# A change to a kernel

A Trainium2 kernel in raw Bass. Each change is traced through the code before it is run; then its result is given, and at the end why.

## The inputs

From the reference program:

~~~python
kernel_name = 'mk_conv_attn_hybrid_d2_conv_nhwc128_a3e8ec'
~~~

The reference program's inputs, by name, type and shape:

~~~text
x: float32 [8, 56, 56, 128]
L0_conv_w_in: float32 [128, 128]
L0_conv_b_in: float32 [128]
L0_conv_dw_w: float32 [128, 1, 3, 3]
L0_conv_dw_b: float32 [128]
L0_conv_bn_g: float32 [128]
L0_conv_bn_b: float32 [128]
L0_conv_bn_m: float32 [128]
L0_conv_bn_v: float32 [128]
L0_conv_w_off: float32 [128, 72]
L0_conv_b_off: float32 [72]
L0_conv_w_msk: float32 [128, 36]
L0_conv_b_msk: float32 [36]
L0_conv_w_out: float32 [128, 128]
L0_conv_b_out: float32 [128]
L0_conv_ln1_g: float32 [128]
L0_conv_ln1_b: float32 [128]
L0_conv_w_fc1: float32 [128, 512]
L0_conv_b_fc1: float32 [512]
L0_conv_w_fc2: float32 [512, 128]
L0_conv_b_fc2: float32 [128]
L0_conv_ln2_g: float32 [128]
L0_conv_ln2_b: float32 [128]
L0_conv_gamma1: float32 [128]
L0_conv_gamma2: float32 [128]
L1_attn_Wq: float32 [128, 128]
L1_attn_Wk: float32 [128, 128]
L1_attn_Wv: float32 [128, 128]
L1_ffn_router_w: float32 [128, 8]
L1_ffn_router_b: float32 [8]
L1_ffn_expert_w: float32 [8, 128, 128]
L1_ffn_expert_b: float32 [8, 128]
~~~

## The kernel

This version passes the check below. Parts that the changes do not touch are left out, as marked.

~~~python
from contextlib import ExitStack
import concourse.bass as bass
from concourse import mybir
F32 = mybir.dt.float32
I32 = mybir.dt.int32
U32 = mybir.dt.uint32
ALU = mybir.AluOpType
ACT = mybir.ActivationFunctionType
AX = mybir.AxisListType
C = 128
IMG = 56
PAD = IMG + 2
TOK = IMG * IMG
ROWS = 8
CH = ROWS * IMG
NJ = IMG // ROWS
TT = 112
NT = CH // TT
G = 4
CG = C // G
P9 = 9
GP = G * P9
CORNERS = 4
# ... lines 24 to 29 stand in the diff
PRIMED = 16
RING = 4
HID = 4 * C
NH = HID // C
NE = 8
NEG = -1.0e30
PT_BANKS = (6, 3)
FC1_BANKS = (6, 3)
K_BANK = 6
ROUTE_BANK = 3
# ... lines 40 to 42 left out
class Steps:
    def __init__(self, eng, sem):
        self.eng, self.sem, self.n = eng, sem, 0
    def did(self, ins):
        ins.then_inc(self.sem, 1)
        self.n += 1
        return ins
    def wait(self):
        self.eng.wait_ge(self.sem, self.n)
    def restart(self):
        self.wait()
        self.eng.sem_clear(self.sem)
        self.n = 0
def per_parity(j):
    return (NJ + 1) // 2 if j % 2 == 0 else NJ // 2
def build(nc, x, w, consts, out):
    N = x.shape[0]
    NTOK = N * TOK
    TILES = NTOK // 128
# ... lines 62 to 65 left out
    table = nc.dram_tensor("column_table", (TABLES * POS * G * PAD, 2 * CG), F32).ap()
    idx_d = nc.dram_tensor("corner_index", (NTOK, GP), U32).ap()
    wts_d = nc.dram_tensor("corner_weight", (NTOK, GP * CORNERS), F32).ap()
    tok_d = nc.dram_tensor("tokens", (NTOK, C), F32).ap()
    ctx = ExitStack()
    def sb(name, shape, dt=F32):
        return ctx.enter_context(nc.sbuf_tensor(name, shape, dt))
    def sem(name):
        return ctx.enter_context(nc.semaphore(name))
    with ctx:
        bank = [ctx.enter_context(nc.psum_tensor(f"bank{i}", [128, 512], F32)) for i in range(8)]
        ident = sb("ident", [128, 128])
        diag = sb("diag", [C, P9, C])
        w_in = sb("w_in", [C, C])
        w_om = sb("w_om", [C, 3 * GP])
        w_out = sb("w_out", [C, C])
        w_fc1 = sb("w_fc1", [C, HID])
        w_fc2 = sb("w_fc2", [C, NH, C])
        b_fc1 = sb("b_fc1", [C, NH])
        wq = sb("wq", [C, C])
        wk = sb("wk", [C, C])
        wv = sb("wv", [C, C])
# ... lines 88 to 95 stand in the diff
        ln_a = sb("ln_a", [128, 2, C])
        ln_c = sb("ln_c", [128, 2, C])
        b_rt = sb("b_rt", [TT, NE])
        b_om = sb("b_om", [TT, 3 * GP])
        grid = sb("grid", [TT, 2, NT, GP])
        gidx = sb("gidx", [TT, NT * GP])
        ioff = sb("ioff", [TT, N])
        causal = sb("causal", [TT, 3 * TT + CH])
        lower = sb("lower", [TT, NE * NE])
        xin = sb("xin", [TT, 2, NT, C])
        xpad = sb("xpad", [C, PAD, PAD])
        xflat = sb("xflat", [C, 2, CH])
        proj = sb("proj", [TT, 2, NT, C])
        hT = sb("hT", [C, 2, CH])
# ... lines 110 to 115 stand in the diff
        yT = sb("yT", [128, 128])
        z = sb("z", [128, BLK, C])
        x1 = sb("x1", [128, BLK, C])
        st = sb("st", [128, BLK, 6])
        mv = sb("mv", [128, BLK, 2])
        nwt = sb("nwt", [128, 6, BLK])
# ... lines 122 to 142 left out
        arena = sb("arena", [128, 14 * NT * GP + 3 * NT * G + 2 * (NE + 1) * C])
        S = arena[0:TT, 0:NJ * CH].rearrange("p (c n) -> p c n", c=NJ)
        ng = NT * GP
        pos, above, low, frac, my = (
            arena[0:TT, 2 * ng * k:2 * ng * (k + 1)].rearrange("p (a e) -> p a e", a=2) for k in range(5))
        rnd = arena[0:TT, 10 * ng:12 * ng].bitcast(I32).rearrange("p (a e) -> p a e", a=2)
        spot = arena[0:TT, 12 * ng:13 * ng]
        msk = arena[0:TT, 13 * ng:14 * ng]
        mred = arena[0:TT, 14 * ng:14 * ng + 3 * NT * G].rearrange("p (a e) -> p a e", a=3)
        hid = arena[:, 0:NH * 512].rearrange("p (m n) -> p m n", m=NH)
        x1T = arena[:, NH * 512:NH * 512 + BLK * 128]
        gamma = arena[:, 0:2 * C].rearrange("p (k c) -> p k c", k=2)
        x1s = arena[:, NH * 512 + BLK * 128:NH * 512 + 2 * BLK * 128].rearrange("p (k c) -> p k c", k=BLK)
        picked = arena[0:TT, 14 * ng + 3 * NT * G:].rearrange("p (b e c) -> p b e c", b=2, c=C)
        wts_p = bank[WTS_BANK][:, 0:GP * CORNERS]
        zeros = v[0:PAD, 0:2, :].rearrange("p g d -> p (g d)")
        cst_in = sem("cst_in")
        border_out = sem("border_out")
        x_in = [sem(f"x_in{i}") for i in range(2)]
        table_out = [sem(f"table_out{i}") for i in range(2)]
        iw_out = [sem(f"iw_out{i}") for i in range(2)]
# ... lines 164 to 170 stand in the diff
        tok_in = [sem(f"tok_in{i}") for i in range(2)]
        o_out = sem("o_out")
        zeroed = sem("zeroed")
        pad_zeroed = sem("pad_zeroed")
        consts_made = sem("consts_made")
        f_turned = sem("f_turned")
        f_padded = sem("f_padded")
# ... lines 178 to 180 left out
        f_convolved = sem("f_convolved")
        f_hidden = sem("f_hidden")
        f_logits = sem("f_logits")
        f_logits_read = sem("f_logits_read")
        f_mask_shifted = sem("f_mask_shifted")
        f_mask_exp = sem("f_mask_exp")
        f_iw_made = sem("f_iw_made")
# ... lines 188 to 231 left out
        experts_read = sem("experts_read")
        o_made = sem("o_made")
# ... lines 234 to 240 stand in the diff
        idx_ch = idx_d.rearrange("(n j t p) e -> n j p t e", n=N, j=NJ, t=NT)
        wts_ch = wts_d.rearrange("(n j t p) e -> n j p t e", n=N, j=NJ, t=NT)
        idx_t = idx_d.rearrange("(t p) e -> t p e", p=128)
        wts_t = wts_d.rearrange("(t p) e -> t p e", p=128)
        x_slot = x_tok.rearrange("(s k p) c -> s p k c", k=BLK, p=128)
# ... lines 246 to 257 stand in the diff
                eng.sem_inc(x_, FIRST)
        def units(i, j, q):
# ... lines 260 to 262 left out
        def units_of(par, i, j, q):
# ... lines 264 to 272 left out
        def timeline(eng, first_image, tile, attention, experts_front, mlp):
            def attended(p, a):
                return 2 * p + a // NJ, a % NJ
            def slots(p):
                fixed = isinstance(p, int)
                for n in range(SLOTS2):
# ... lines 279 to 291 left out
                                      s, i * NJ + j if att else 0)
                    last = fixed and p == PAIRS - 1 and n == SLOTS2 - 1
# ... lines 294 to 300 stand in the diff
            with eng.Fori(1, PAIRS - 1) as p:
# ... lines 302 to 306 left out
                experts_front((i, j), None, None, SLOTS, i * NJ + j)
# ... lines 308 to 367 stand in the diff
                    for half in range(2):
# ... lines 369 to 381 stand in the diff
                    .get(j, (i, ()))
# ... lines 383 to 414 stand in the diff
                    sp.sem_inc(passed, 1)
                    sp.wait_ge(iw_out[par], PRIMED + (i + 1) * (32 * per_parity(par)))
                    sp.sem_inc(passed, 1)
            def ring_load(p, t):
                r = (p * PAIR_TILES + t) % RING
                sp.wait_ge(ring_free, p * PAIR_TILES + t + 1)
                sp.sem_inc(passed, 1)
                if not (isinstance(p, int) and p * PAIR_TILES + t == 0):
                    sp.wait_ge(iw_in, (p * PAIR_TILES + t) * 32)
                    sp.sem_inc(passed, 1)
                sp.dma_start(idx_r[:, bass.ds(r, 1)].rearrange("p o e -> p (o e)"), idx_t[p * PAIR_TILES + t])\
                    .then_inc(iw_in, 16)
                sp.dma_start(wts_r[:, bass.ds(r, 1)].rearrange("p o e -> p (o e)"), wts_t[p * PAIR_TILES + t])\
                    .then_inc(iw_in, 16)
            def tile(p, n, k):
                t = n * BLK + k + RING
                if isinstance(p, int) and p * PAIR_TILES + t >= TILES:
# ... lines 432 to 438 stand in the diff
                    image_ready(2 * p + 2)
                ring_load(p, t)
# ... lines 441 to 444 left out
            def mlp(s, n, last, fronts, n_att, between):
# ... lines 446 to 448 left out
                sp.sem_inc(passed, 1)
                sp.dma_start(tok_slot[s], z[:, :, :]).then_inc(tok_out, 16)
                if not last:
                    sp.dma_start(x1[:, :, :], x_slot[s + 1]).then_inc(xb_in, 16)
                sp.wait_ge(tok_out, PRIMED + s * 16 + 16)
                sp.sem_inc(passed, 1)
                for h in range(2):
                    if not (isinstance(s, int) and s == 0):
                        sp.wait_ge(t1_made, FIRST + s * (2 * NT) + NT * (h - 1))
                        sp.sem_inc(passed, 1)
                    sp.dma_start(tin[:, h], tok_pair[s, h]).then_inc(tok_in[h], 16)
            def experts_front(unit, ahead, third, s, n_att):
# ... lines 461 to 464 left out
                if unit:
                    i, j = unit
                    sp.wait_ge(o_made, FIRST + i * NJ + j + 1)
                    sp.sem_inc(passed, 1)
                    sp.dma_start(out_ch[i, j], o[:, :, :]).then_inc(o_out, 16)
            timeline(sp, first_image, tile, attention, experts_front, mlp)
# ... lines 471 to 478 stand in the diff
                    pool.sem_inc(tile_begun, 1)
                    for e in range(GP):
                        pool.indirect_dma_start(
                            ring[:, r, e * CORNERS:(e + 1) * CORNERS, :].rearrange("p s c -> p (s c)"), None,
                            source, bass.IndirectOffsetOnAxis(ap=idx_r[:, r, e:e + 1], axis=0),
                        ).then_inc(gathered[r], 16)
                        if e == 5:
                            if r:
                                pool.wait_ge(gathered[r - 1], q * (16 * GP) + 16 * GP)
# ... lines 488 to 502 stand in the diff
                    turned_tile(p * PAIR_TILES + n * BLK + k - 1)
# ... lines 504 to 579 left out
            def keep_turned(i, c):
                act.wait_ge(f_turned, FIRST + i * NJ + c + 1)
                act.activation(xpad[:, 1 + ROWS * c:1 + ROWS * (c + 1), 1:1 + IMG],
                               bank[1][:, 0:CH].rearrange("c (h w) -> c h w", w=IMG), ACT.Copy)\
                    .then_inc(f_padded, 1)
# ... lines 585 to 590 stand in the diff
                    fi, fj = 2 * p + f // NJ, f % NJ
                    for c in turned_in(fi, fj):
                        if c == 0:
# ... lines 594 to 603 stand in the diff
                    act.wait_ge(xm_turned, FIRST + g + 1)
                    act.activation(xnT[:, :], bank[0][:, 0:CH], ACT.Copy).then_inc(xmT_kept, 1)
# ... lines 606 to 613 stand in the diff
                    act.wait_ge(gate_made, FIRST + g + 1)
                    for m in range(2 * NT):
                        t, half = m // 2, m % 2
                        if m == 2:
                            act.wait_ge(gate_turned, FIRST + g + 1)
                            act.activation(gT[:, :], bank[0][0:NE, 0:CH], ACT.Copy).then_inc(gT_kept, 1)
# ... lines 620 to 626 left out
                        ins.then_inc(picked_made, 1)
            timeline(act, first_image, tile, attention, experts_front, mlp)
        @block.vector
        def _(dve):
# ... lines 631 to 634 left out
            def rsqrt(val, n, p, eps, scratch):
                ve, half, y_, a_, b_ = (scratch[0:p, k, 0:n] for k in range(5))
                step.did(dve.tensor_scalar(ve, val, eps, None, ALU.add))
                step.wait()
                step.did(dve.tensor_scalar(half, ve, -0.5, None, ALU.mult))
                step.did(dve.tensor_scalar(seed[0:p, 0:n], ve.bitcast(I32), -0.5, MAGIC, ALU.mult, ALU.add))
                step.wait()
                cur = seed[0:p, 0:n].bitcast(F32)
                for _ in range(3):
                    step.did(dve.tensor_tensor(a_, cur, cur, ALU.mult))
                    step.wait()
                    step.did(dve.tensor_tensor(b_, a_, half, ALU.mult))
                    step.wait()
                    step.did(dve.scalar_tensor_tensor(y_, b_, 1.5, cur, ALU.add, ALU.mult))
                    step.wait()
                    cur = y_
                return y_
            def layer_norm(src, dst, n, p, eps):
# ... lines 653 to 658 left out
                r = rsqrt(mv[0:p, 0:n, 1], n, p, eps, nwt)
                for k in range(n - 1):
                    step.did(dve.tensor_scalar(dst[:, k, :], src[:, k, :], mv[0:p, k, 0:1], r[:, k:k + 1],
# ... lines 662 to 691 stand in the diff
            def multiply(p, n, k):
                t = p * PAIR_TILES + n * BLK + k
                r = t % RING
# ... lines 695 to 701 left out
            def sum_up(p, n, k):
                t = p * PAIR_TILES + n * BLK + k
                dve.wait_ge(weighted, FIRST + t + 1)
                dve.sem_inc(dve_passed, 1)
# ... lines 706 to 757 left out
            def attention(i, j, h, s, fronts, first, second):
# ... lines 759 to 789 left out
                for q in range(NT):
# ... lines 791 to 807 left out
                    dve.scalar_tensor_tensor(t1[:, q, :], bank[1][0:TT, 0:C], rinv[:, 1:2], tin[:, h, q, :],
                                             ALU.mult, ALU.add).then_inc(t1_made, 1)
# ... lines 810 to 813 left out
                step.restart()
            def flatten(i, c):
                dve.wait_ge(f_padded, FIRST + i * NJ + c + 1)
                dve.wait_ge(f_projected, FIRST + i * NJ + max(c - 1, 0))
                dve.tensor_copy(xflat[:, c % 2].rearrange("c (t r w) -> c r t w", t=NT, w=IMG),
                                xpad[:, 1 + ROWS * c:1 + ROWS * (c + 1), 1:1 + IMG]
# ... lines 820 to 836 stand in the diff
                dve.wait_ge(f_logits, FIRST + i * NJ + j + 1)
                for a in range(2):
                    step.did(dve.tensor_tensor(pos[:, a].rearrange("p (t e) -> p t e", t=NT),
                                               lt[:, :, a * GP:(a + 1) * GP], grid[:, a], ALU.add))
                dve.tensor_tensor(msk.rearrange("p (t e) -> p t e", t=NT), lt[:, :, 2 * GP:3 * GP],
                                  b_om[:, 2 * GP:].unsqueeze(1).broadcast_to([TT, NT, GP]), ALU.add)\
                    .then_inc(f_logits_read, 1)
                step.wait()
                dve.wait_ge(f_logits_read, FIRST + i * NJ + j + 1)
                step.did(dve.tensor_reduce(mred[:, 0], by_group, AX.X, ALU.max))
                step.did(dve.tensor_scalar(pos[:, 1], pos[:, 1], float(ROWS * j), None, ALU.add))
                step.wait()
                dve.tensor_tensor(by_group, by_group, mred[:, 0].unsqueeze(2).broadcast_to([TT, NT * G, P9]),
                                  ALU.subtract).then_inc(f_mask_shifted, 1)
                step.did(dve.tensor_scalar(pos, pos, 0.0, float(IMG + 1), ALU.max, ALU.min))
                step.wait()
                step.did(dve.tensor_copy(rnd, pos))
                step.wait()
                step.did(dve.tensor_tensor(above, rnd, pos, ALU.is_gt))
                step.wait()
                step.did(dve.tensor_tensor(low, rnd, above, ALU.subtract))
                step.wait()
                step.did(dve.tensor_scalar(low, low, float(IMG), None, ALU.min))
                step.wait()
                step.did(dve.tensor_tensor(frac, pos, low, ALU.subtract))
                step.did(dve.scalar_tensor_tensor(spot, low[:, 1], float(G * PAD), low[:, 0], ALU.mult, ALU.add))
                step.wait()
                step.did(dve.scalar_tensor_tensor(spot, spot, 1.0, gidx[:, :], ALU.mult, ALU.add))
                step.wait()
                dve.wait_ge(iw_out[j % 2], PRIMED + (i * per_parity(j) + j // 2) * 32)
                step.did(dve.tensor_scalar(idx_s[:, j % 2], spot, ioff[:, bass.ds(i, 1)], None, ALU.add))
            def front_weights(i, j):
                by_group = msk.rearrange("p (g e) -> p g e", e=P9)
                dve.wait_ge(f_mask_exp, FIRST + i * NJ + j + 1)
                step.did(dve.tensor_reduce(mred[:, 1], by_group, AX.X, ALU.add))
                step.wait()
                step.did(dve.reciprocal(mred[:, 2], mred[:, 1]))
                step.wait()
                step.did(dve.tensor_tensor(by_group, by_group,
                                           mred[:, 2].unsqueeze(2).broadcast_to([TT, NT * G, P9]), ALU.mult))
                step.wait()
                step.did(dve.tensor_tensor(my[:, 1], msk, frac[:, 1], ALU.mult))
                step.wait()
                step.did(dve.tensor_tensor(my[:, 0], msk, my[:, 1], ALU.subtract))
                step.wait()
                corner = wts_s[:, j % 2].rearrange("p (e x y) -> p y x e", y=2, x=2)
                for dy in range(2):
                    step.did(dve.tensor_tensor(corner[:, dy, 1], my[:, dy], frac[:, 0], ALU.mult))
                step.wait()
                for dy in range(2):
                    step.did(dve.tensor_tensor(corner[:, dy, 0], my[:, dy], corner[:, dy, 1], ALU.subtract))
                step.restart()
                dve.sem_inc(f_iw_made, 1)
# ... lines 890 to 939 left out
            def experts_front(unit, ahead, third, s, n_att):
# ... lines 941 to 965 left out
                step.restart()
            timeline(dve, first_image, tile, attention, experts_front, mlp)
        @block.tensor
        def _(pe):
# ... lines 970 to 976 stand in the diff
                    p, f = PAIRS, 0
# ... lines 978 to 984 left out
            def project(t, k):
                pe.wait_ge(y_made, FIRST + t + 1)
                pe.wait_ge(z_kept, FIRST + t)
                pe.transpose(bank[7][:, 0:128], y[:, k % 2], ident[:, :]).then_inc(y_turned, 1)
                pe.wait_ge(yT_kept, FIRST + t + 1)
                pe.matmul(bank[7][:, 128:128 + C], yT[:, :], w_out[:, :], start=True, stop=True).then_inc(z_made, 1)
# ... lines 991 to 1012 left out
            def attention(i, j, h, s, fronts, first, second):
# ... lines 1014 to 1046 left out
                for q in range(NT):
# ... lines 1048 to 1050 left out
                    for c in range(j + 1):
# ... lines 1052 to 1058 left out
                        for t in range(NT):
                            ins = pe.matmul(bank[1][0:TT, 0:C], pT[:, c % 2, t], v[:, NT * c + t],
                                            start=(c == 0 and t == 0), stop=(c == j and t == NT - 1))
                        ins.then_inc(pv_made, 1)
# ... lines 1063 to 1072 stand in the diff
                pe.wait_ge(f_proj_kept, FIRST + i * NJ + c)
                for t in range(NT):
                    ins = pe.matmul(bank[3][0:TT, t * C:(t + 1) * C], xflat[:, c % 2, t * TT:(t + 1) * TT],
# ... lines 1076 to 1087 stand in the diff
                    fi, fj = 2 * p + f // NJ, f % NJ
                    banks_left(ahead, s, n_att)
# ... lines 1090 to 1093 left out
                if ahead:
                    for c in turned_in(fi, fj):
                        pe.wait_ge(f_hidden, FIRST + fi * NJ + fj)
                        turn_x(fi, c)
                    if isinstance(fi, int) and fi == 0:
                        pe.wait_ge(f_padded, FIRST + NJ)
                    elif turned_in(fi, fj):
# ... lines 1101 to 1112 stand in the diff
                        pe.wait_ge(f_logits_read, FIRST + fi * NJ + fj)
                    for t in range(NT):
                        ins = pe.transpose(bank[0][:, t * TT:(t + 1) * TT], xn[:, t, :], ident[0:TT, 0:TT])
                    ins.then_inc(xm_turned, 1)
                if ahead:
                    for c in turned_in(fi, fj):
                        project_x(fi, c)
# ... lines 1120 to 1130 stand in the diff
                    return
                if ahead and turned_in(fi, fj):
                    pe.wait_ge(f_proj_kept, FIRST + fi * NJ + min(fj + 2, NJ))
                for t in range(NT):
                    ins = pe.matmul(bank[ROUTE_BANK][0:TT, t * NE:(t + 1) * NE], xnT[:, t * TT:(t + 1) * TT], w_rt[:, :],
                                    start=True, stop=True)
                ins.then_inc(route_made, 1)
# ... lines 1138 to 1166 left out
def shape_constants(n_images):
# ... lines 1168 to 1170 left out
    grid = np.zeros((TT, 2, NT, GP), np.float32)
    grid[:, 0] = (p % IMG)[:, None, None] + (e % P9 // 3)[None, None, :]
    grid[:, 1] = (p // IMG)[:, None, None] + 2 * np.arange(NT)[None, :, None] + (e % P9 % 3)[None, None, :]
    gidx = np.tile((e // P9 * PAD).astype(np.float32), (TT, NT))
    ioff = np.tile((np.arange(n_images) % TABLES * POS * G * PAD).astype(np.float32), (TT, 1))
    causal = np.where(np.arange(3 * TT + CH)[None, :] <= p[:, None] + 3 * TT, 0.0, NEG).astype(np.float32)
    lower = np.tile(np.tril(np.ones((NE, NE), np.float32), -1).reshape(1, -1), (TT, 1))
    return {"ident": np.eye(128, dtype=np.float32), "grid": grid.reshape(TT, -1), "gidx": gidx, "ioff": ioff,
            "causal": causal, "lower": lower}
def kernel(**inputs):
    import numpy as np
    import concourse.bacc as bacc
    from concourse.bass_utils import run_bass_kernel_spmd
    nc = bacc.Bacc("TRN2", target_bir_lowering=False, num_devices=1)
# ... lines 1185 to 1190 stand in the diff
           for k, a in given.items()}
    out = nc.dram_tensor("out_0", arrays["x"].shape, F32, kind="ExternalOutput").ap()
    build(nc, aps["x"], aps, {k: aps["const_" + k] for k in consts}, out)
    r = run_bass_kernel_spmd(nc, [{"in_" + k: a for k, a in given.items()}], core_ids=[0])
    return r.results[0]["out_0"]
~~~

## The check

Each version is built for the chip and then run in the instruction-level simulator with its race detector on. The run must end, and the outputs must be finite and agree with the reference within bounds. A version can fail by a data race, a semaphore race, a deadlock, NaN or inf, wrong values, a read of memory that it has not written, or a refusal by the build. The simulator fills memory that was never written with NaN and refuses most reads of bytes that still belong to an earlier tile.

## Change 1, to the kernel above

~~~diff
--- before.py
+++ after.py
@@ -24,6 +24,7 @@
 POS = IMG + 1
 BLK = 7
 SLOTS2 = 7
+CONV_AFTER = 2
 TABLES = 3
 LEAD = 8
 FIRST = 1
@@ -88,8 +89,8 @@
         w_rt = sb("w_rt", [C, NE])
         w_ex = sb("w_ex", [C, NE, C])
         b_ex = sb("b_ex", [NE, C])
-        cols = sb("cols", [C, 16])
-        dw = sb("dw", [C, P9])
+        cols = sb("cols", [C, 5 + P9])
+        fold = sb("fold", [C, 3])
         b_in = sb("b_in", [TT, C])
         b_out = sb("b_out", [128, C])
         b_fc2 = sb("b_fc2", [128, C])
@@ -110,6 +111,10 @@
         idx_s = sb("idx_s", [TT, 2, NT * GP], U32)
         wts_s = sb("wts_s", [TT, 2, NT * GP * CORNERS])
         ring = sb("ring", [128, RING, GP * CORNERS, CG])
+        x0 = ring[0:TT].rearrange("p r e c -> p (r e c)")[:, 0:NJ * NT * C]\
+            .rearrange("p (j t c) -> p j t c", j=NJ, c=C)
+        proj0 = ring[0:TT].rearrange("p r e c -> p (r e c)")[:, NJ * NT * C:2 * NJ * NT * C]\
+            .rearrange("p (j t c) -> p j t c", j=NJ, c=C)
         idx_r = sb("idx_r", [128, RING, GP], U32)
         wts_r = sb("wts_r", [128, RING, GP * CORNERS])
         y = sb("y", [128, 2, C])
@@ -164,7 +169,13 @@
         iw_in = sem("iw_in")
         passed = sem("passed")
         table_zeroed = sem("table_zeroed")
-        first_in = sem("first_in")
+        x0_in = [sem(f"x0_in{j}") for j in range(NJ)]
+        ident_in = sem("ident_in")
+        w_in_in = sem("w_in_in")
+        b_in_in = sem("b_in_in")
+        cols_in = sem("cols_in")
+        w_om_in = sem("w_om_in")
+        b_om_in = sem("b_om_in")
         gathered = [sem(f"gathered{i}") for i in range(RING)]
         xb_in = sem("xb_in")
         tok_out = sem("tok_out")
@@ -234,7 +245,7 @@
         dve_steps = sem("dve_steps")
         dve_passed = sem("dve_passed")
         SC, SH, TMP = 0, 1, 2
-        BG, BB, BM, BV, DB = 4, 5, 6, 7, 8
+        BV, BG, BB, BM, DB, DW = range(6)
         table_v = table.rearrange("(n y g x) (b d) -> n y g x b d", n=TABLES, y=POS, g=G, x=PAD, b=2)
         x_ch = x.rearrange("n (j t r) w c -> n j (r w) t c", j=NJ, t=NT, r=2)
         x_tok = x.rearrange("n h w c -> (n h w) c")
@@ -246,12 +257,15 @@
         tok_slot = tok_d.rearrange("(s k p) c -> s p k c", k=BLK, p=128)
         tok_pair = tok_d.rearrange("(s h t p) c -> s h p t c", h=2, t=NT, p=TT)
         out_ch = out.rearrange("n h w c -> (n h w) c").rearrange("(n j t p) c -> n j p t c", n=N, j=NJ, t=NT)
-        def column(v_):
-            return v_.rearrange("(p a) -> p a", a=1)
         NCONST = [0]
-        other_places = table.rearrange("(n y g x) d -> n y (g x d)", n=TABLES, y=POS, g=G, x=PAD)[1:]\
-            .rearrange("n y (x k) -> x (n y) k", x=PAD)
-        ZERO_STORES = NJ - 1
+        BORDERS = 4
+        def zero_borders(eng, n, count):
+            for y0, below in ((0, 0), (POS - 1, 1)):
+                eng.dma_start(table_v[n, y0, :, 1:1 + IMG, below].rearrange("g x d -> x g d"),
+                              zeros[0:IMG, 0:G * CG].rearrange("p (g d) -> p g d", g=G)).then_inc(count, 16)
+            for x_ in (0, PAD - 1):
+                eng.dma_start(table_v[n, :, :, x_].rearrange("y g b d -> y g (b d)"),
+                              zeros[0:POS, :].rearrange("p (g d) -> p g d", g=G)).then_inc(count, 16)
         STORES = 16 * CORNERS
         def primed(eng, sems):
             for x_ in sems:
@@ -294,7 +308,7 @@
                     mlp(s, n, last, (p, fronts[1] + 1), i * NJ + j + 1 if att else 0,
                         None if last else (p, n, BLK))
             first_image()
-            for f in range(LEAD):
+            for f in range(1, LEAD):
                 experts_front(None, (0, f), None, 0, 0)
             tile(0, 0, 0)
             slots(0)
@@ -308,60 +322,21 @@
         block = ctx.enter_context(nc.Block())
         @block.sync
         def _(sp):
-            def const(dst, src, count=None):
-                sp.dma_start(dst, src).then_inc(cst_in if count is None else count, 16)
-                if count is None:
-                    NCONST[0] += 1
-            with nc.allow_non_contiguous_dma("constants"):
-                for col, name in ((BV, "bn_v"), (BG, "bn_g"), (BB, "bn_b"), (BM, "bn_m"), (DB, "dw_b")):
-                    const(cols[:, col:col + 1], column(w[name]), first_in)
-                const(dw[:, :], w["dw_w"].rearrange("c a h w -> c (a h w)"), first_in)
-                const(ident[:, :], consts["ident"], first_in)
-                sp.dma_start(xin[:, 0], x_ch[0, 0]).then_inc(x_in[0], 16)
-                sp.dma_start(xin[:, 1], x_ch[0, 1]).then_inc(x_in[1], 16)
-                const(w_in[:, :], w["w_in"])
-                off_v = w["w_off"].rearrange("c (e a) -> c a e", a=2)
-                boff_v = w["b_off"].partition_broadcast(TT).rearrange("p (e a) -> p a e", a=2)
-                for a in range(2):
-                    const(w_om[:, a * GP:(a + 1) * GP], off_v[:, a, :])
-                    const(b_om[:, a * GP:(a + 1) * GP], boff_v[:, a, :])
-                const(w_om[:, 2 * GP:], w["w_msk"])
-                const(b_om[:, 2 * GP:], w["b_msk"].partition_broadcast(TT))
-                const(b_in[:, :], w["b_in"].partition_broadcast(TT))
-                const(grid[:, :, :, :], consts["grid"].rearrange("p (a t e) -> p a t e", a=2, t=NT))
-                const(ioff[:, :], consts["ioff"])
-                const(w_out[:, :], w["w_out"])
-                const(w_fc1[:, :], w["w_fc1"])
-                const(w_fc2[:, :, :], w["w_fc2"].rearrange("(m p) c -> p m c", p=C))
-                const(b_fc1[:, :], w["b_fc1"].rearrange("(m p) -> p m", p=C))
-                const(wq[:, :], w["Wq"])
-                const(wk[:, :], w["Wk"])
-                const(wv[:, :], w["Wv"])
-                const(w_rt[:, :], w["router_w"])
-                const(w_ex[:, :, :], w["expert_w"].rearrange("e d c -> d e c"))
-                const(b_ex[:, :], w["expert_b"])
-                for k, (g_, a_, c_) in enumerate((("gamma1", "ln1_g", "ln1_b"), ("gamma2", "ln2_g", "ln2_b"))):
-                    const(gamma[:, k, :], w[g_].partition_broadcast(128))
-                    const(ln_a[:, k, :], w[a_].partition_broadcast(128))
-                    const(ln_c[:, k, :], w[c_].partition_broadcast(128))
-                const(causal[:, :], consts["causal"])
-                const(lower[:, :], consts["lower"], iw_out[0])
-                const(b_rt[:, :], w["router_b"].partition_broadcast(TT), iw_out[1])
-                const(b_out[:, :], w["b_out"].partition_broadcast(128), tok_out)
-                const(b_fc2[:, :], w["b_fc2"].partition_broadcast(128), o_out)
+            sp.dma_start(x0[:, 0], x_ch[0, 0]).then_inc(x0_in[0], 16)
+            sp.dma_start(ident[:, :], consts["ident"]).then_inc(ident_in, 16)
+            sp.dma_start(w_in[:, :], w["w_in"]).then_inc(w_in_in, 16)
+            sp.dma_start(x0[:, 1], x_ch[0, 1]).then_inc(x0_in[1], 16)
+            sp.dma_start(b_in[:, :], w["b_in"].partition_broadcast(TT)).then_inc(b_in_in, 16)
+            for c in range(2, NJ):
+                sp.dma_start(x0[:, c], x_ch[0, c]).then_inc(x0_in[c], 16)
             sp.wait_ge(zeroed, 1)
-            for y0, below in ((0, 0), (POS - 1, 1)):
-                sp.dma_start(table_v[0, y0, :, 1:1 + IMG, below].rearrange("g x d -> x g d"),
-                             zeros[0:IMG, 0:G * CG].rearrange("p (g d) -> p g d", g=G)).then_inc(border_out, 16)
-            for x0 in (0, PAD - 1):
-                sp.dma_start(table_v[0, :, :, x0].rearrange("y g b d -> y g (b d)"),
-                             zeros[0:POS, :].rearrange("p (g d) -> p g d", g=G)).then_inc(border_out, 16)
-            sp.wait_ge(border_out, 16 * 4)
+            zero_borders(sp, 0, border_out)
             def load_x(i, c):
                 sp.wait_ge(f_turned, FIRST + i * NJ + max(c - 1, 0))
                 sp.sem_inc(passed, 1)
                 sp.dma_start(xin[:, c % 2], x_ch[i, c]).then_inc(x_in[c % 2], 16)
             def fill_table(i, c):
+                source = proj0[:, c] if isinstance(i, int) and i == 0 else proj[:, c % 2]
                 sp.wait_ge(f_proj_kept, FIRST + i * NJ + c + 1)
                 sp.sem_inc(passed, 1)
                 for below in range(2):
@@ -369,13 +344,24 @@
                         y0 = ROWS * c + 1 - below + half * NT
                         sp.dma_start(table_v[i % TABLES, y0:y0 + NT, :, 1:1 + IMG, below]
                                      .rearrange("t g x d -> x (t g) d"),
-                                     proj[half * IMG:(half + 1) * IMG, c % 2].rearrange("p t (g d) -> p (t g) d", g=G))\
+                                     source[half * IMG:(half + 1) * IMG].rearrange("p t (g d) -> p (t g) d", g=G))\
                             .then_inc(table_out[c % 2], 16)
+            def store_corners(i, j):
+                sp.wait_ge(f_iw_made, FIRST + i * NJ + j + 1)
+                sp.sem_inc(passed, 1)
+                sp.dma_start(idx_ch[i, j], idx_s[:, j % 2].rearrange("p (t e) -> p t e", t=NT))\
+                    .then_inc(iw_out[j % 2], 16)
+                sp.dma_start(wts_ch[i, j], wts_s[:, j % 2].rearrange("p (t e) -> p t e", t=NT))\
+                    .then_inc(iw_out[j % 2], 16)
             def first_image():
                 for c in range(NJ):
-                    if c + 2 < NJ:
-                        load_x(0, c + 2)
+                    if c == NJ - 2:
+                        store_corners(0, 0)
                     fill_table(0, c)
+                sp.wait_ge(iw_out[0], PRIMED + 32)
+                for r in range(3):
+                    ring_load(0, r)
+                sp.dma_start(x1[:, :, :], x_slot[0]).then_inc(xb_in, 16)
             def front(p, f):
                 i, j = 2 * p + f // NJ, f % NJ
                 i1, fresh = {0: (i, (2, 3)), 1: (i, (4,)), 2: (i, (5,)), 3: (i, (6,)), 5: (i + 1, (0, 1))}\
@@ -383,32 +369,12 @@
                 if not (isinstance(i1, int) and (i1 == 0 or i1 >= N)):
                     for c in fresh:
                         load_x(i1, c)
-                if isinstance(i, int) and i == 1 and j == 0:
-                    sp.wait_ge(table_zeroed, 16 * ZERO_STORES)
                 for c in turned_in(i, j):
                     fill_table(i, c)
-                if isinstance(i, int) and i == 0 and j < NJ - 1:
-                    y0 = j * (TABLES - 1) * POS // (NJ - 1)
-                    y1 = (j + 1) * (TABLES - 1) * POS // (NJ - 1)
-                    sp.dma_start(other_places[:, y0:y1],
-                                 zeros.unsqueeze(1).broadcast_to([PAD, y1 - y0, 2 * C]))\
-                        .then_inc(table_zeroed, 16)
-                sp.wait_ge(f_iw_made, FIRST + i * NJ + j + 1)
-                sp.sem_inc(passed, 1)
-                sp.dma_start(idx_ch[i, j], idx_s[:, j % 2].rearrange("p (t e) -> p t e", t=NT))\
-                    .then_inc(iw_out[j % 2], 16)
-                sp.dma_start(wts_ch[i, j], wts_s[:, j % 2].rearrange("p (t e) -> p t e", t=NT))\
-                    .then_inc(iw_out[j % 2], 16)
-                if isinstance(i, int) and i == 0 and j < 2:
-                    if j == 0:
-                        for par in range(2):
-                            sp.wait_ge(table_out[par], STORES * per_parity(par))
-                    sp.wait_ge(iw_out[j], PRIMED + 32)
-                    for r in ((0, 1, 2), (3,))[j]:
-                        assert (r + 1) * 128 <= (j + 1) * CH
-                        ring_load(0, r)
-                    if j == 0:
-                        sp.dma_start(x1[:, :, :], x_slot[0]).then_inc(xb_in, 16)
+                store_corners(i, j)
+                if isinstance(i, int) and i == 0 and j == 1:
+                    sp.wait_ge(iw_out[1], PRIMED + 32)
+                    ring_load(0, 3)
             def image_ready(i):
                 for par in range(2):
                     sp.wait_ge(table_out[par], (i + 1) * (STORES * per_parity(par)))
@@ -432,7 +398,7 @@
                     return
                 if isinstance(p, int) and p * PAIR_TILES + t == RING:
                     image_ready(0)
-                    sp.wait_ge(table_zeroed, 16 * ZERO_STORES)
+                    sp.wait_ge(table_zeroed, 16 * BORDERS * (TABLES - 1))
                 if t == PAIR_TILES // 2:
                     image_ready(2 * p + 1)
                 if t == PAIR_TILES:
@@ -471,8 +437,38 @@
             sp.wait_ge(o_out, PRIMED + 16 * N * NJ)
         @block.gpsimd
         def _(pool):
+            def const(dst, src, count=None):
+                pool.dma_start(dst, src).then_inc(cst_in if count is None else count, 16)
+                if count is None:
+                    NCONST[0] += 1
             pool.memset(zeros, 0.0).then_inc(zeroed, 1)
-            pool.dma_start(gidx[:, :], consts["gidx"]).then_inc(gathered[RING - 1], 16)
+            const(gidx[:, :], consts["gidx"], gathered[RING - 1])
+            with nc.allow_non_contiguous_dma("constants"):
+                const(w_out[:, :], w["w_out"])
+                const(b_out[:, :], w["b_out"].partition_broadcast(128), tok_out)
+                const(w_fc1[:, :], w["w_fc1"])
+                const(w_fc2[:, :, :], w["w_fc2"].rearrange("(m p) c -> p m c", p=C))
+                const(b_fc1[:, :], w["b_fc1"].rearrange("(m p) -> p m", p=C))
+                const(b_fc2[:, :], w["b_fc2"].partition_broadcast(128), o_out)
+                for k, (g_, a_, c_) in enumerate((("gamma1", "ln1_g", "ln1_b"), ("gamma2", "ln2_g", "ln2_b"))):
+                    const(gamma[:, k, :], w[g_].partition_broadcast(128))
+                    const(ln_a[:, k, :], w[a_].partition_broadcast(128))
+                    const(ln_c[:, k, :], w[c_].partition_broadcast(128))
+                const(wq[:, :], w["Wq"])
+                const(wk[:, :], w["Wk"])
+                const(wv[:, :], w["Wv"])
+                const(w_rt[:, :], w["router_w"])
+                const(w_ex[:, :, :], w["expert_w"].rearrange("e d c -> d e c"))
+                const(b_ex[:, :], w["expert_b"])
+                const(causal[:, :], consts["causal"])
+                const(lower[:, :], consts["lower"])
+                const(b_rt[:, :], w["router_b"].partition_broadcast(TT))
+            pool.wait_ge(zeroed, 1)
+            for n in range(1, TABLES):
+                zero_borders(pool, n, table_zeroed)
+            pool.wait_ge(border_out, 16 * BORDERS)
+            for par in range(2):
+                pool.wait_ge(table_out[par], STORES * per_parity(par))
             def fill_ring(q, source):
                 for r in range(RING):
                     pool.wait_ge(iw_in, q * (RING * 32) + (r + 1) * 32)
@@ -488,15 +484,23 @@
                             else:
                                 pool.wait_ge(gathered[RING - 1], q * (16 * GP) + PRIMED)
                             pool.sem_inc(tile_ready, 1)
-            fill_ring(0, table[0:POS * G * PAD])
-            with pool.Fori(1, TILES // RING) as q:
-                fill_ring(q, table)
+            ends = [(n + 1) * TOK // 128 // RING for n in range(TABLES - 1)] + [TILES // RING]
+            for n in range(TABLES):
+                with pool.Fori(ends[n - 1] if n else 0, ends[n]) as q:
+                    fill_ring(q, table[0:(n + 1) * POS * G * PAD])
             pool.wait_ge(gathered[RING - 1], 16 * GP * (TILES // RING) + PRIMED)
             pool.sem_inc(tile_ready, 1)
         @block.scalar
         def _(act):
             primed(act, (f_padded, f_hidden, f_mask_exp, yT_kept, x1T_kept, hid_kept, xnT_kept, qkv_kept, s_copied,
                          p_made, pT_kept[0], xmT_kept, route_exp, gT_kept, picked_made, wts_kept))
+            with nc.allow_non_contiguous_dma("constants"):
+                act.dma_start(cols[:, :], w["cols"]).then_inc(cols_in, 16)
+                act.dma_start(w_om[:, :], w["w_om"]).then_inc(w_om_in, 16)
+                act.dma_start(b_om[:, :], w["b_om"].partition_broadcast(TT)).then_inc(b_om_in, 16)
+                act.dma_start(grid[:, :, :, :], consts["grid"].rearrange("p (a t e) -> p a t e", a=2, t=NT))\
+                    .then_inc(iw_out[0], 16)
+                act.dma_start(ioff[:, :], consts["ioff"]).then_inc(iw_out[1], 16)
             act.wait_ge(pad_zeroed, 1)
             def tile(p, n, k):
                 if k % BLK:
@@ -585,6 +589,19 @@
             def first_image():
                 for c in range(NJ):
                     keep_turned(0, c)
+                    if c == CONV_AFTER:
+                        hidden(0, 0)
+                    if c == NJ - 2:
+                        mask_exponentials(0, 0)
+                act.wait_ge(consts_made, 3)
+            def hidden(fi, fj):
+                act.wait_ge(f_convolved, FIRST + fi * NJ + fj + 1)
+                act.wait_ge(f_logits, FIRST + fi * NJ + max(fj - 1, 0))
+                act.activation(hT[:, fj % 2], bank[1][:, 0:CH], ACT.Gelu,
+                               bias=fold[:, SH:SH + 1], scale=fold[:, SC:SC + 1]).then_inc(f_hidden, 1)
+            def mask_exponentials(fi, fj):
+                act.wait_ge(f_mask_shifted, FIRST + fi * NJ + fj + 1)
+                act.activation(msk, msk, ACT.Exp).then_inc(f_mask_exp, 1)
             def experts_front(unit, ahead, third, s, n_att):
                 if ahead:
                     p, f = ahead
@@ -594,10 +611,7 @@
                             act.wait_ge(f_convolved, FIRST + fi * NJ)
                             act.wait_ge(f_flat, FIRST + fi * NJ)
                         keep_turned(fi, c)
-                    act.wait_ge(f_convolved, FIRST + fi * NJ + fj + 1)
-                    act.wait_ge(f_logits, FIRST + fi * NJ + max(fj - 1, 0))
-                    act.activation(hT[:, fj % 2], bank[1][:, 0:CH], ACT.Gelu,
-                                   bias=cols[:, SH:SH + 1], scale=cols[:, SC:SC + 1]).then_inc(f_hidden, 1)
+                    hidden(fi, fj)
                 if unit:
                     i, j = unit
                     g = i * NJ + j
@@ -606,8 +620,7 @@
                 if third:
                     tile(*third)
                 if ahead:
-                    act.wait_ge(f_mask_shifted, FIRST + fi * NJ + fj + 1)
-                    act.activation(msk, msk, ACT.Exp).then_inc(f_mask_exp, 1)
+                    mask_exponentials(fi, fj)
                 if unit:
                     act.wait_ge(route_shifted, FIRST + g + 1)
                     act.activation(lg[:, :, :], lg[:, :, :], ACT.Exp).then_inc(route_exp, 1)
@@ -662,30 +675,43 @@
                                                ALU.subtract, ALU.mult))
                 return dve.tensor_scalar(dst[:, n - 1, :], src[:, n - 1, :], mv[0:p, n - 1, 0:1], r[:, n - 1:n],
                                          ALU.subtract, ALU.mult)
-            dve.memset(xpad[:, :, :], 0.0).then_inc(pad_zeroed, 1)
-            dve.wait_ge(first_in, 16 * 7)
-            r = rsqrt(cols[:, BV:BV + 1], 1, C, 1e-5, nwt)
-            step.did(dve.tensor_tensor(cols[:, SC:SC + 1], cols[:, BG:BG + 1], r, ALU.mult))
-            step.did(dve.tensor_tensor(cols[:, TMP:TMP + 1], cols[:, DB:DB + 1], cols[:, BM:BM + 1], ALU.subtract))
-            step.wait()
-            step.did(dve.scalar_tensor_tensor(cols[:, SH:SH + 1], cols[:, TMP:TMP + 1], cols[:, SC:SC + 1],
-                                              cols[:, BB:BB + 1], ALU.mult, ALU.add))
-            for k in range(P9):
-                step.did(dve.tensor_scalar(diag[:, k, :], ident[:, :], dw[:, k:k + 1], None, ALU.mult))
-            step.wait()
-            dve.sem_inc(consts_made, 1)
-            dve.wait_ge(cst_in, 16 * NCONST[0])
-            for x_ in (iw_out[0], iw_out[1], tok_out, o_out, gathered[RING - 1]):
-                dve.wait_ge(x_, PRIMED)
-            step.did(dve.tensor_tensor(ln_a[:, :, :], ln_a[:, :, :], gamma[:, :, :], ALU.mult))
-            step.did(dve.tensor_tensor(ln_c[:, :, :], ln_c[:, :, :], gamma[:, :, :], ALU.mult))
-            for a in range(2):
-                step.did(dve.tensor_tensor(grid[:, a], grid[:, a],
-                                           b_om[:, a * GP:(a + 1) * GP].unsqueeze(1).broadcast_to([TT, NT, GP]),
-                                           ALU.add))
-            step.restart()
+            for edge in (0, PAD - 1):
+                dve.memset(xpad[:, edge, :], 0.0)
+                dve.memset(xpad[:, 1:1 + IMG, edge:edge + 1], 0.0)
+            dve.sem_inc(pad_zeroed, 1)
             dve.sem_inc(ring_free, RING)
-            dve.sem_inc(consts_made, 1)
+            def fold_conv():
+                dve.wait_ge(cols_in, 16)
+                r = rsqrt(cols[:, BV:BV + 1], 1, C, 1e-5, nwt)
+                step.did(dve.tensor_tensor(fold[:, SC:SC + 1], cols[:, BG:BG + 1], r, ALU.mult))
+                step.did(dve.tensor_tensor(fold[:, TMP:TMP + 1], cols[:, DB:DB + 1], cols[:, BM:BM + 1],
+                                           ALU.subtract))
+                step.wait()
+                step.did(dve.scalar_tensor_tensor(fold[:, SH:SH + 1], fold[:, TMP:TMP + 1], fold[:, SC:SC + 1],
+                                                  cols[:, BB:BB + 1], ALU.mult, ALU.add))
+                dve.wait_ge(ident_in, 16)
+                for k in range(P9):
+                    step.did(dve.tensor_scalar(diag[:, k, :], ident[:, :], cols[:, DW + k:DW + k + 1], None, ALU.mult))
+                step.restart()
+                dve.sem_inc(consts_made, 1)
+            def shift_grid():
+                dve.wait_ge(b_om_in, 16)
+                for x_ in (iw_out[0], iw_out[1], gathered[RING - 1]):
+                    dve.wait_ge(x_, PRIMED)
+                for a in range(2):
+                    step.did(dve.tensor_tensor(grid[:, a], grid[:, a],
+                                               b_om[:, a * GP:(a + 1) * GP].unsqueeze(1).broadcast_to([TT, NT, GP]),
+                                               ALU.add))
+                step.restart()
+                dve.sem_inc(consts_made, 1)
+            def late_constants():
+                dve.wait_ge(cst_in, 16 * NCONST[0])
+                for x_ in (tok_out, o_out):
+                    dve.wait_ge(x_, PRIMED)
+                step.did(dve.tensor_tensor(ln_a[:, :, :], ln_a[:, :, :], gamma[:, :, :], ALU.mult))
+                step.did(dve.tensor_tensor(ln_c[:, :, :], ln_c[:, :, :], gamma[:, :, :], ALU.mult))
+                step.restart()
+                dve.sem_inc(consts_made, 1)
             def keep_z(t, k):
                 dve.wait_ge(z_made, FIRST + t + 1)
                 dve.tensor_tensor(z[:, k, :], bank[7][:, 128:128 + C], b_out[:, :], ALU.add).then_inc(z_kept, 1)
@@ -820,17 +846,28 @@
                                 .rearrange("c (r t) w -> c r t w", t=NT)).then_inc(f_flat, 1)
             def keep_projected(i, c):
                 dve.wait_ge(f_projected, FIRST + i * NJ + c + 1)
-                if not (isinstance(i, int) and i == 0 and c < 2):
+                target = proj[:, c % 2]
+                if isinstance(i, int) and i == 0:
+                    target = proj0[:, c]
+                else:
                     dve.wait_ge(table_out[c % 2], (i * per_parity(c) + c // 2) * STORES)
-                dve.tensor_tensor(proj[:, c % 2], bank[3][0:TT, :].rearrange("p (t c) -> p t c", t=NT),
+                dve.tensor_tensor(target, bank[3][0:TT, :].rearrange("p (t c) -> p t c", t=NT),
                                   b_in[:, :].unsqueeze(1).broadcast_to([TT, NT, C]), ALU.add)\
                     .then_inc(f_proj_kept, 1)
             def first_image():
+                fold_conv()
                 flatten(0, 0)
+                dve.wait_ge(b_in_in, 16)
                 for c in range(NJ):
                     if c + 1 < NJ:
                         flatten(0, c + 1)
                     keep_projected(0, c)
+                    if c == CONV_AFTER:
+                        shift_grid()
+                        front_positions(0, 0)
+                    if c == NJ - 3:
+                        front_weights(0, 0)
+                late_constants()
             def front_positions(i, j):
                 lt = bank[0][0:TT, :].rearrange("p (t e) -> p t e", t=NT)
                 by_group = msk.rearrange("p (g e) -> p g e", e=P9)
@@ -970,7 +1007,6 @@
             primed(pe, (f_turned, f_projected, f_convolved, f_logits, y_turned, z_made, x1_turned, fc1_made,
                         fc2_made, xn_turned, qkv_made, s_made, p_turned, pv_made, xm_turned, route_made,
                         gate_turned, bias_made, experts_made))
-            pe.wait_ge(consts_made, 1)
             def banks_left(fronts, n_mlp, n_att):
                 p, f = fronts
                 if isinstance(p, int) and 2 * NJ * p + f > N * NJ:
@@ -1063,10 +1099,15 @@
                     if q == 1 and second:
                         tile(*second)
             def turn_x(i, c):
-                pe.wait_ge(x_in[c % 2], (i * per_parity(c) + c // 2) * 16 + 16)
+                if isinstance(i, int) and i == 0:
+                    source = x0[:, c]
+                    pe.wait_ge(x0_in[c], 16)
+                else:
+                    source = xin[:, c % 2]
+                    pe.wait_ge(x_in[c % 2], ((i - 1) * per_parity(c) + c // 2) * 16 + 16)
                 pe.wait_ge(f_padded, FIRST + i * NJ + c)
                 for t in range(NT):
-                    ins = pe.transpose(bank[1][:, t * TT:(t + 1) * TT], xin[:, c % 2, t, :], ident[0:TT, 0:TT])
+                    ins = pe.transpose(bank[1][:, t * TT:(t + 1) * TT], source[:, t, :], ident[0:TT, 0:TT])
                 ins.then_inc(f_turned, 1)
             def project_x(i, c):
                 pe.wait_ge(f_flat, FIRST + i * NJ + c + 1)
@@ -1076,12 +1117,35 @@
                                     w_in[:, :], start=True, stop=True)
                 ins.then_inc(f_projected, 1)
             def first_image():
+                pe.wait_ge(ident_in, 16)
                 turn_x(0, 0)
-                pe.wait_ge(consts_made, 2)
+                pe.wait_ge(w_in_in, 16)
                 for c in range(NJ):
                     if c + 1 < NJ:
+                        if c == CONV_AFTER:
+                            pe.wait_ge(consts_made, 1)
+                            pe.wait_ge(f_padded, FIRST + c + 1)
+                            convolve(0, 0)
+                            pe.wait_ge(f_hidden, FIRST + 1)
                         turn_x(0, c + 1)
                     project_x(0, c)
+                    if c == CONV_AFTER:
+                        pe.wait_ge(w_om_in, 16)
+                        find_logits(0, 0)
+                pe.wait_ge(consts_made, 3)
+            def convolve(fi, fj):
+                for k in range(P9):
+                    dy, dx = k // 3, k % 3
+                    ins = pe.matmul(bank[1][:, 0:CH], diag[:, k, :],
+                                    xpad[:, ROWS * fj + dy:ROWS * fj + dy + ROWS, dx:dx + IMG],
+                                    start=(k == 0), stop=(k == P9 - 1))
+                ins.then_inc(f_convolved, 1)
+            def find_logits(fi, fj):
+                pe.wait_ge(f_hidden, FIRST + fi * NJ + fj + 1)
+                for t in range(NT):
+                    ins = pe.matmul(bank[0][0:TT, t * C:t * C + 3 * GP], hT[:, fj % 2, t * TT:(t + 1) * TT],
+                                    w_om[:, :], start=True, stop=True)
+                ins.then_inc(f_logits, 1)
             def experts_front(unit, ahead, third, s, n_att):
                 if ahead:
                     p, f = ahead
@@ -1101,12 +1165,7 @@
                         pe.wait_ge(f_padded, FIRST + fi * NJ + min(fj + 2, NJ))
                     if not turned_in(fi, fj):
                         pe.wait_ge(f_hidden, FIRST + fi * NJ + fj)
-                    for k in range(P9):
-                        dy, dx = k // 3, k % 3
-                        ins = pe.matmul(bank[1][:, 0:CH], diag[:, k, :],
-                                        xpad[:, ROWS * fj + dy:ROWS * fj + dy + ROWS, dx:dx + IMG],
-                                        start=(k == 0), stop=(k == P9 - 1))
-                    ins.then_inc(f_convolved, 1)
+                    convolve(fi, fj)
                 if unit:
                     pe.wait_ge(xm_made, FIRST + g + 1)
                     if ahead:
@@ -1120,11 +1179,7 @@
                 if unit:
                     pe.wait_ge(xmT_kept, FIRST + g + 1)
                 if ahead:
-                    pe.wait_ge(f_hidden, FIRST + fi * NJ + fj + 1)
-                    for t in range(NT):
-                        ins = pe.matmul(bank[0][0:TT, t * C:t * C + 3 * GP], hT[:, fj % 2, t * TT:(t + 1) * TT],
-                                        w_om[:, :], start=True, stop=True)
-                    ins.then_inc(f_logits, 1)
+                    find_logits(fi, fj)
                 if third:
                     tile(*third)
                 if not unit:
@@ -1185,6 +1240,11 @@
     arrays = {"x": np.ascontiguousarray(inputs["x"])}
     for long, short in _NAMES.items():
         arrays[short] = np.ascontiguousarray(inputs[long])
+    taken = {n: arrays.pop(n) for n in ("bn_v", "bn_g", "bn_b", "bn_m", "dw_b", "dw_w", "w_off", "w_msk", "b_off", "b_msk")}
+    columns = [taken[n].reshape(C, 1) for n in ("bn_v", "bn_g", "bn_b", "bn_m", "dw_b")]
+    arrays["cols"] = np.concatenate(columns + [taken["dw_w"].reshape(C, P9)], axis=1)
+    arrays["w_om"] = np.concatenate([taken["w_off"][:, 0::2], taken["w_off"][:, 1::2], taken["w_msk"]], axis=1)
+    arrays["b_om"] = np.concatenate([taken["b_off"][0::2], taken["b_off"][1::2], taken["b_msk"]])
     consts = shape_constants(arrays["x"].shape[0])
     given = {**arrays, **{"const_" + k: a for k, a in consts.items()}}
     aps = {k: nc.dram_tensor("in_" + k, a.shape, mybir.dt.from_np(a.dtype), kind="ExternalInput").ap()
~~~

### Trace

1. Hunks in order.
- Constants: CONV_AFTER = 2 is added.
- SBUF: cols becomes [C, 14], fold [C, 3] replaces dw, and x0 and proj0 are views of ring.
- Semaphores: first_in goes; x0_in[7], ident_in, w_in_in, b_in_in, cols_in, w_om_in and b_om_in come.
- zero_borders replaces the full zeroing of tables 1 and 2.
- timeline: the prologue runs fronts 1..7, because front (0,0) moves into first_image.
- sync: constants leave, x0 loads come, store_corners is split out, and first_image loads ring tiles 0..2.
- gpsimd: issues most constants and the table borders, waits on border_out and table_out, and runs three Fori ranges.
- scalar: loads cols, w_om, b_om, grid and ioff; hidden and mask_exponentials are split out.
- vector: only the xpad edges are cleared; fold_conv, shift_grid and late_constants come; front_positions(0,0) and front_weights(0,0) run inside first_image.
- tensor: turn_x reads x0; convolve and find_logits are called at c == 2; x_in counts use i - 1.
- host: arrays are packed into cols, w_om and b_om.

2. ring views. A ring slot holds 144*32 = 4608 floats per partition. x0 takes floats 0..3583 and proj0 takes 3584..7167, so slots 0 and 1 are used. Can a gather overwrite them early? gpsimd runs `pool.wait_ge(table_out[par], STORES * per_parity(par))` for both parities before `fill_ring`: 256 and 192, with STORES = 64. That covers all stores out of proj0, and each store follows f_proj_kept, f_projected, f_flat, f_padded and f_turned, so the reads of x0 are finished too. An image 1 store cannot supply the count, since keep_projected(1, c) first waits on table_out for image 0. Ordered.

3. Table borders. For b=0 a fill writes y 1..56, and for b=1 it writes y 0..55, both at x 1..56. zero_borders writes (y=0, b=0), (y=56, b=1) and x = 0 and 57 for all 57 y. Every byte of a table gets written and the two sets are disjoint, so no wait is needed between fill and border. table_zeroed ends at 8*16 = 128, and sp waits for 16*4*2 = 128.

4. Gather ranges. ends = [24//4, 49//4, TILES//4] = [6, 12, ...]. Tiles 0..23 end at token 3071, inside image 0. Tiles 24..47 end at 6143, inside image 1, and sp runs image_ready(1) at t = 24. Tile 48 declares all three tables, but its own tokens (6144..6271) belong to image 1; image_ready(2) comes at t = 49. The rows actually named lie in table 1. The declared span includes table 2, whose fills were issued slots earlier; the index values do not reach it. A small residual doubt remains.

5. zeros lives in v. When is v overwritten? sp waits for table_zeroed at t == RING, in tile(0,0,0), before ring_load of tile 4. Tile 4 is one of the seven of slot 0, and the first attention input needs slot 0's tokens. The border reads therefore finish before v is rewritten.

6. Priming counts. grid gives iw_out[0] its 16, ioff gives iw_out[1] its 16, and gidx gives gathered[3] its 16; shift_grid waits for all three. b_out and b_fc2 prime tok_out and o_out and are awaited in late_constants. The first idx store follows f_iw_made, which follows shift_grid. These counts close.

7. First-image progress. PE at c = 2 waits for consts_made 1 (fold_conv runs first on vector), then for f_padded FIRST+3 (chunks 0..2), then convolves rows 0..9 of xpad. The gelu runs on scalar after keep_turned(0,2), f_hidden reaches FIRST+1, then turn_x(0,3), project_x(0,2) and find_logits follow. Vector does flatten(0,3), keep_projected(0,2), shift_grid, front_positions(0,0). Scalar's keep_turned(0,3) has its f_turned. No cycle appears.

8. xpad edges. The four memsets carry no increment; `dve.sem_inc(pad_zeroed, 1)` stands after them. The Trainium skill's PSUM page states that a trailing sequencer increment is not a completion signal. Scalar writes only the interior, which is disjoint. The PE convolution reads the edges after consts_made 1; fold_conv's step waits count later Vector instructions. That page calls the Vector queue strict FIFO, and the Vector page says the next op starts after a drain of the pipe, though it warns the drain is not a data-visibility fence. The trailing increment is kept as a secondary suspicion.

9. Moved front_positions and the arena. Which bytes does it write, and who else uses them during the prologue? `pos` is k = 0 of `arena[0:TT, 2 * ng * k:2 * ng * (k + 1)]` with ng = 4*36 = 144, hence arena columns 0..287 on partitions 0..111. The unchanged line `gamma = arena[:, 0:2 * C]` puts gamma in columns 0..255 of all 128 partitions. The two overlap on 256 columns. The arena declaration lies between hunks whose offset stays +5, so it did not change.

10. Who writes gamma? gpsimd: `const(gamma[:, k, :], w[g_].partition_broadcast(128))`, counted in cst_in. Who waits for cst_in on vector? Only late_constants, called after the loop in first_image. Previously `dve.wait_ge(cst_in, 16 * NCONST[0])` and the two gamma products stood before any front. Now front_positions(0, 0) runs at c = 2 and front_weights(0, 0) at c = 4, both before late_constants.

11. Does another wait order the gamma DMAs before pos? Vector's waits before it are cols_in, ident_in, b_in_in, f_padded, f_projected, b_om_in, the three primed semaphores and f_logits. gathered[3] counts gidx, the first DMA on the gpsimd queue; gamma follows five more cst_in constants and b_out/b_fc2, and completion of one DMA says nothing about later ones. f_logits leads back to w_om_in, w_in_in, x0_in and ident_in, none of them cst_in. In the other direction gpsimd waits for nothing from vector before issuing gamma. The DMA write to arena 0..255 and Vector's `tensor_tensor(pos[:, a]...)`, and its later reads of pos, are unordered: a data race.

12. Values. If gamma lands first, pos overwrites it, and late_constants multiplies ln_a and ln_c by clamped coordinates on partitions 0..111: wrong layer norms. If gamma lands later, positions may be corrupted. Any timing leaves an unordered pair, and the usual timing also damages values.

13. Other operands. cols[:, DW+k:DW+k+1] with DW = 5 spans columns 5..13 of 14. The packed columns follow BV, BG, BB, BM, DB. w_om packs even, odd and mask columns. All are in range and legal.

14. Weighing. The arena overlap between gamma and pos is certain from printed lines and met in the first image, before any output exists. With the race detector on, the unordered DMA and Vector writes should be reported before wrong values could be compared. The xpad edge increment is a lesser suspect of the same kind. The forecast is a data race.

Verdict before the run: it fails with a data race (chance of passing: 4 in 100).

### Result

The version failed with a data race.

~~~text
RaceCondition: Single-core race (core 0)
WRITE(arena) without proper synchronization with prior op WRITE(arena) that updates cst_in to 80, but this WRITE only waited on cst_in >= 0. The prior op is SDMA packets on SWDGE queue 0 (qPoolDynamic) engines 0,1,2,3,4,5,6,7,8,9,10,11,12,13,14,15 (#7 on engine 0).
Prior Instruction I-3901 :  PL DMACopy out=[dt.float32@arena_set:[[4368, 128], [1, 128]]] in=[dt.float32@in_gamma1_set:[[0, 128], [1, 128]]] queue=qPoolDynamic mode=Copy oob_is_err=True cce_op=AluOpType.bypass single_packet=False ant_dge_precooked=False  update:S[cst_in]+=16
Current Instruction I-15309 : DVE TensorTensor wait:S[f_logits]>=2 out=[dt.float32@arena_set:[[4368, 112], [1, 144]]] in=[dt.float32@bank0_set:[[512, 112], [128, 4], [1, 36]], dt.float32@grid_set:[[288, 112], [1, 144]]] op=AluOpType.add  update:S[dve_steps]++1
~~~

## Trying a fix

Steps 9 to 11 found this fault. The prior write, I-3901, is the `gamma1` constant load into `arena`, counted in `cst_in`. The current one, I-15309, is the DVE add into `pos[:, 0]`, 144 columns on 112 partitions, which waited on `f_logits` but on no count of `cst_in`. Moving `gamma` beyond the front's scratch removes the overlap.

~~~diff
--- before.py
+++ after.py
@@ -157,5 +157,5 @@
         hid = arena[:, 0:NH * 512].rearrange("p (m n) -> p m n", m=NH)
         x1T = arena[:, NH * 512:NH * 512 + BLK * 128]
-        gamma = arena[:, 0:2 * C].rearrange("p (k c) -> p k c", k=2)
+        gamma = arena[:, 14 * ng + 3 * NT * G + 2 * NE * C:].rearrange("p (k c) -> p k c", k=2)
         x1s = arena[:, NH * 512 + BLK * 128:NH * 512 + 2 * BLK * 128].rearrange("p (k c) -> p k c", k=BLK)
         picked = arena[0:TT, 14 * ng + 3 * NT * G:].rearrange("p (b e c) -> p b e c", b=2, c=C)
~~~

`gamma` now takes columns 4112 to 4367, exactly 256. The front ends at 2064, `S` at 3136 and `x1s` at 3840; only `picked` shares the bytes, and Scalar waits for `consts_made` 3 before its experts' work. No space or count is added, and front (0, 0) stays early. Risks left are a later fault hidden by this one, such as tile 48 declaring table 2 early, and left-out uses of `arena`. Chance of passing: 77 in 100.

The patched version stopped with an error in the simulator.

~~~text
RuntimeError: Attempt to update semaphore #129 tok_out but it's being used by a software dma
~~~

### A second try, on top of the first

The run shows the `arena` race gone; a second fault, which it had hidden, now stops the run. The message says `tok_out` is being updated while it is used by a software DMA. Change 1 moved `const(b_out[:, :], ...)` to the gpsimd queue, whose DMAs are software-generated, yet left `tok_out` as its count. Sync later adds to the same semaphore with `sp.dma_start(tok_slot[s], ...)`, a hardware-generated DMA. `b_fc2` and `o_out` form the same pair with `sp.dma_start(out_ch[i, j], ...)`. `gathered[RING - 1]` stays with gpsimd, and `iw_out` is primed by Scalar and stored by Sync, both hardware queues. This repair keeps the initial 16 of both counts and brings it from a hardware queue. Scalar already issues such priming loads, so both loads move there and no count changes.

~~~diff
--- before.py
+++ after.py
@@ -446,9 +446,7 @@
             with nc.allow_non_contiguous_dma("constants"):
                 const(w_out[:, :], w["w_out"])
-                const(b_out[:, :], w["b_out"].partition_broadcast(128), tok_out)
                 const(w_fc1[:, :], w["w_fc1"])
                 const(w_fc2[:, :, :], w["w_fc2"].rearrange("(m p) c -> p m c", p=C))
                 const(b_fc1[:, :], w["b_fc1"].rearrange("(m p) -> p m", p=C))
-                const(b_fc2[:, :], w["b_fc2"].partition_broadcast(128), o_out)
                 for k, (g_, a_, c_) in enumerate((("gamma1", "ln1_g", "ln1_b"), ("gamma2", "ln2_g", "ln2_b"))):
                     const(gamma[:, k, :], w[g_].partition_broadcast(128))
@@ -502,4 +500,6 @@
                     .then_inc(iw_out[0], 16)
                 act.dma_start(ioff[:, :], consts["ioff"]).then_inc(iw_out[1], 16)
+                act.dma_start(b_out[:, :], w["b_out"].partition_broadcast(128)).then_inc(tok_out, 16)
+                act.dma_start(b_fc2[:, :], w["b_fc2"].partition_broadcast(128)).then_inc(o_out, 16)
             act.wait_ge(pad_zeroed, 1)
             def tile(p, n, k):
~~~

Both semaphores are now raised by Scalar and Sync queues only, as `iw_out` is. `late_constants` still waits for `PRIMED` on each, before Vector's work that the token and output stores depend on, so the first 16 stays ordered before later increments. `NCONST` never counted these loads. The remaining risk is a later fault not yet reached: the gathers of tile 48 declare all of `table` before `image_ready(2)`, and left-out lines may matter. Chance of passing: 77 in 100.

The patched version passed the check.

The second run confirms that `gamma` at columns 4112 to 4367 and hardware queues for `b_out` and `b_fc2` together pass in the simulator; the patched version was not run on a chip. The race is cured, since the front no longer touches those bytes, and no wait is added. Given up is the gpsimd queue for two loads. `o_out` was mended unseen, as no run had reported it; tile 48's span is only declared wide: its tokens belong to image 1, and `ioff` keeps the rows that it names in table 1.

## Why change 1 failed

The deciding rule comes from the message and the Trainium skill's DMA page: only a DMA's full completion count shows that its data landed. Before the change, `gamma` lay in the same place, and the wait for all constants and both gamma products stood before `first_image`, which protected it. A chip would be harmed too (not run): even if gamma landed first, `pos` would overwrite it before the products read it.

The second fault has its own rule, which comes from the simulator's message: a semaphore used by a software DMA may not also be updated by another source. Before the change, Sync issued both the priming loads and the stores, so each count had one kind of queue. Whether a chip would be harmed by the mixed count was not run.

The trace in hindsight. The forecast was right for the first fault. Steps 9 to 11 decided it. Step 11 is false in one count: "gamma follows five more cst_in constants and b_out/b_fc2". Four of those constants come first (w_out, w_fc1, w_fc2, b_fc1), and gamma1 is the fifth, which gives the printed 80; b_out and b_fc2 do precede it, as stated. Step 6 closed the counts of tok_out and o_out but did not ask which kind of queue raises each, and so missed the second fault. The border memsets of step 8 are unchanged in the patched version; the simulator accepted them. The table span of step 4 is also unchanged, but the rows named lie in table 1, as that step found.

To carry over. When work on an aliased scratch buffer is moved ahead of a wait for constants, list every constant staged in that buffer and check that its DMA's completion, and its last read, still come before the first scratch write, or give the constant bytes that the moved work does not touch. When a DMA moves to another queue, check also who else raises its semaphore, and whether those DMAs are of the same kind, software or hardware.
